# A change to a kernel

A Trainium2 kernel in Tile. Each change is traced through the code before it is run; then its result is given, and at the end why.

## The inputs

From the reference program:

~~~python
kernel_name = 'mk_adaln_d2_jaxref_r4_a226e6'
~~~

The reference program's inputs, by name, type and shape:

~~~text
L0_attn_x: float32 [8, 1024, 256]
L0_attn_W_query: float32 [256, 256]
L0_attn_W_key: float32 [256, 256]
L0_attn_W_value: float32 [256, 256]
L0_attn_W_proj: float32 [256, 256]
L0_attn_b_proj: float32 [256]
L0_ffn_W_r: float32 [256, 256]
L0_ffn_W_k: float32 [256, 256]
L0_ffn_W_v: float32 [256, 256]
L0_ffn_mu_r: float32 [256]
L0_ffn_mu_k: float32 [256]
L0_c: float32 [8, 256]
L0_wmod: float32 [256, 1536]
L1_attn_Wq: float32 [256, 256]
L1_attn_Wk: float32 [256, 256]
L1_attn_Wv: float32 [256, 256]
L1_attn_Wo: float32 [256, 256]
L1_ffn_W: float32 [256, 256]
L1_ffn_b: float32 [256]
L1_ffn_lora_down: float32 [4, 100]
L1_ffn_lora_up: float32 [50, 4]
L1_ffn_down_aux: float32 [100, 256]
L1_ffn_up_aux: float32 [256, 50]
L1_c: float32 [8, 256]
L1_wmod: float32 [256, 1536]
~~~

## The kernel

This version passes the check below.

~~~python
from contextlib import ExitStack
import numpy as np
import concourse.bass as bass
import concourse.tile as tile
from concourse import mybir
from concourse._compat import with_exitstack
from concourse.masks import make_identity
F32 = mybir.dt.float32
F32R = mybir.dt.float32r
BF16 = mybir.dt.bfloat16
AF = mybir.ActivationFunctionType
ALU = mybir.AluOpType
B, T, D, H, DH = 8, 1024, 256, 16, 16
P = 128
NB = T // P
NBIG = -3.0e38
VW = 17
PRIO = 0
HB, YB, PTB, LAG, PAB, SMB = 4, 6, 3, 1, 3, 4
@with_exitstack
def kernel_body(
    ctx: ExitStack,
    tc: tile.TileContext,
    x_in,
    wq0, wk0, wv0, wp0, bp0,
    wr0, wkf0, wvf0, mur0, muk0,
    ct0, wmod0,
    wq1, wk1, wv1, wo1,
    wf1, bf1, ldT, luT, daux, uauxT,
    ct1, wmod1,
    rows, ones, rope,
    out,
    units=None,
):
    nc = tc.nc
    PE, ACT, DVE, POOL, SP = nc.tensor, nc.scalar, nc.vector, nc.gpsimd, nc.sync
    cp = ctx.enter_context(tc.tile_pool(name="cp", bufs=1))
    wp = ctx.enter_context(tc.tile_pool(name="wp", bufs=2))
    sp = ctx.enter_context(tc.tile_pool(name="sp", bufs=2))
    ps = ctx.enter_context(tc.tile_pool(name="ps", bufs=1, space=bass.MemoryType.PSUM))
    dp = ctx.enter_context(tc.tile_pool(name="dp", bufs=1, space=bass.MemoryType.DRAM))
    def pa(name):
        return ps.tile([P, 512], F32, tag="pa", name=name, bufs=PAB)
    ident = cp.tile([P, P], F32, tag="ident", name="ident")
    make_identity(nc, ident)
    mask = cp.tile([P, T], BF16, tag="mask", name="mask")
    POOL.memset(mask, 0.0)
    POOL.affine_select(mask[:, T - P :], mask[:, T - P :], [[-1, P]], ALU.is_ge, NBIG,
                       base=0, channel_multiplier=1)
    pw = cp.tile([P, 4], F32, tag="pw", name="pw")
    POOL.memset(pw, -0.5)
    NROW, MROW = 52, 52
    scr = {}
    for l in range(2):
        for i in range(2):
            for n in "qk":
                t = dp.tile([4, 2, NROW, 2, T], F32R, tag=f"scr{n}{l}{i}", name=f"scr{n}{l}{i}")
                POOL.dma_start(t[:, :, 0:4], rows[l, "qk".index(n)])
                scr[l, i, n] = t
    augt = []
    for i in range(3):
        q = cp.tile([P, 2, T], F32R, tag=f"augq{i}", name=f"augq{i}")
        k = cp.tile([P, 2, T], F32R, tag=f"augk{i}", name=f"augk{i}")
        POOL.dma_start(k[MROW::64], ones)
        augt.append((q, k))
    vt = []
    for i in range(2):
        v = cp.tile([P, NB, 288], F32, tag=f"vt{i}", name=f"vt{i}")
        POOL.memset(v, 0.0)
        DVE.memset(v[:, :, 0 : H * VW].rearrange("p j (h w) -> p j h w", w=VW)[:, :, :, 16:17], 1.0)
        vt.append(v)
    x1 = [dp.tile([T, D], F32, tag=f"x1_{b}", name=f"x1_{b}") for b in range(B)]
    modT, gates = {}, {}
    def modulation(l, ct, wmod):
        c = cp.tile([P, 2, B], F32, tag="mod_c", name=f"mod_c{l}")
        SP.dma_start(c, ct.rearrange("(k p) b -> p k b", p=P))
        e = cp.tile([P, 2, B], F32, tag="mod_e", name=f"mod_e{l}")
        ACT.activation(e, c, AF.Exp, scale=-1.0)
        DVE.tensor_scalar(e, e, 1.0, None, ALU.add)
        DVE.reciprocal(e, e)
        s = cp.tile([P, 2, B], F32, tag="mod_s", name=f"mod_s{l}")
        DVE.tensor_tensor(s, c, e, ALU.mult)
        m = cp.tile([P, 4, 2, B], F32, tag=f"modT{l}", name=f"modT{l}")
        g = cp.tile([B, 2, D], F32, tag=f"gates{l}", name=f"gates{l}")
        wm = wmod.rearrange("(k p) n -> p k n", p=P)
        fslot = {0: 0, 1: 1, 3: 2, 4: 3}
        for ch in range(6):
            w = sp.tile([P, 2, D], F32, tag="wst", name=f"wmod{l}_{ch}")
            SP.dma_start(w, wm[:, :, ch * D : (ch + 1) * D])
            p = pa(f"pmod{l}_{ch}")
            if ch in fslot:
                for f in range(2):
                    for k in range(2):
                        PE.matmul(p[:, f * B : (f + 1) * B], w[:, k, f * P : (f + 1) * P], s[:, k, :],
                                  start=(k == 0), stop=(k == 1))
                DVE.tensor_scalar(m[:, fslot[ch], :, :], p[:, 0 : 2 * B].rearrange("p (f b) -> p f b", f=2),
                                  1.0 if ch in (1, 4) else 0.0, None, ALU.add)
            else:
                for k in range(2):
                    PE.matmul(p[:B, :D], s[:, k, :], w[:, k, :], start=(k == 0), stop=(k == 1))
                gi = 0 if ch == 2 else 1
                a = sp.tile([B, D], F32, tag="gab", name=f"gab{l}_{ch}", bufs=1)
                gr = sp.tile([B, D], F32, tag="graw", name=f"graw{l}_{ch}", bufs=1)
                DVE.tensor_copy(gr, p[:B, :D])
                DVE.scalar_tensor_tensor(a, gr, -1.0, gr, ALU.mult, ALU.max)
                DVE.tensor_scalar(a, a, 0.25, None, ALU.max)
                sg = sp.tile([B, D], F32, tag="gsg", name=f"gsg{l}_{ch}", bufs=1)
                DVE.tensor_scalar(sg, gr, 0.0, 2.0, ALU.is_ge, ALU.mult)
                DVE.scalar_tensor_tensor(g[:, gi, :], sg, 1.0, a, ALU.subtract, ALU.mult)
        modT[l], gates[l] = m, g
    mu = cp.tile([P, 2, 2], F32, tag="mu", name="mu")
    SP.dma_start(mu[:, 0, :], mur0.rearrange("(k p) -> p k", p=P))
    SP.dma_start(mu[:, 1, :], muk0.rearrange("(k p) -> p k", p=P))
    def split(dst, src):
        DVE.tensor_copy(dst[:, 0], src)
        POOL.tensor_tensor(dst[:, 1], src, dst[:, 0].bitcast(F32), ALU.subtract)
    def weight(w, tag, name):
        raw = sp.tile([P, 2, D], F32, tag="wst", name=f"raw_{name}")
        SP.dma_start(raw, w.rearrange("(k p) n -> p k n", p=P))
        hl = wp.tile([P, 2, 2, D], F32R, tag=tag, name=f"w_{name}", bufs=1)
        split(hl, raw)
        return hl
    def gated(raw_src, g_bc, tag, name, scale=None, loaded=False):
        if loaded:
            raw = raw_src
        else:
            raw = sp.tile([P, 2, D], F32, tag="wst", name=f"rawg_{name}")
            SP.dma_start(raw, raw_src.rearrange("(k p) n -> p k n", p=P))
        wg = sp.tile([P, 2, D], F32, tag="wst", name=f"wg_{name}")
        gb = g_bc.unsqueeze(1).broadcast_to((P, 2, D))
        if scale is None:
            POOL.tensor_tensor(wg, raw, gb, ALU.mult)
        else:
            DVE.scalar_tensor_tensor(wg, raw, scale, gb, ALU.mult, ALU.mult)
        hl = wp.tile([P, 2, 2, D], F32R, tag=tag, name=f"wgs_{name}", bufs=1)
        split(hl, wg)
        return hl
    W = {}
    TERMS = ((0, 0), (0, 1), (1, 0))
    def layer_weights(l):
        if l == 0:
            W["q"], W["k"], W["v"] = (weight(w, t, f"{t}0") for w, t in ((wq0, "wq"), (wk0, "wk"), (wv0, "wv")))
        else:
            W["q"], W["k"], W["v"] = (weight(w, t, f"{t}1") for w, t in ((wq1, "wq"), (wk1, "wk"), (wv1, "wv")))
    def ffn_weights():
        W["r"], W["kf"] = weight(wr0, "wr", "r0"), weight(wkf0, "wkf", "kf0")
    wtot = cp.tile([P, 2, D], F32, tag="wtot", name="wtot")
    def lora_weight():
        ld = sp.tile([P, D], F32, tag="lw", name="ld", bufs=2)
        SP.dma_start(ld[:100, 0:4], ldT)
        da = sp.tile([P, D], F32, tag="lw", name="da", bufs=2)
        SP.dma_start(da[:100, :], daux)
        p1 = pa("p_l1")
        PE.matmul(p1[:4, :D], ld[:100, 0:4], da[:100, :], start=True, stop=True)
        t1 = sp.tile([P, D], F32, tag="lw", name="t1", bufs=2)
        DVE.tensor_copy(t1[:4, :], p1[:4, :D])
        lu = sp.tile([P, D], F32, tag="lw", name="lu", bufs=2)
        SP.dma_start(lu[:4, 0:50], luT)
        p2 = pa("p_l2")
        PE.matmul(p2[:50, :D], lu[:4, 0:50], t1[:4, :], start=True, stop=True)
        t2 = sp.tile([P, D], F32, tag="lw", name="t2", bufs=2)
        DVE.tensor_copy(t2[:50, :], p2[:50, :D])
        ua = sp.tile([P, D], F32, tag="lw", name="ua", bufs=2)
        SP.dma_start(ua[:50, :], uauxT)
        SP.dma_start(wtot, wf1.rearrange("(k p) n -> p k n", p=P))
        p3 = pa("p_l3")
        for k in range(2):
            PE.matmul(p3[:, k * D : (k + 1) * D], t2[:50, k * P : (k + 1) * P], ua[:50, :], start=True, stop=True)
        DVE.tensor_tensor(wtot, wtot, p3.rearrange("p (k n) -> p k n", k=2), ALU.add)
    bias_bc = {}
    def bias_load(l, src):
        t = cp.tile([P, D], F32, tag=f"bias{l}", name=f"bias{l}")
        SP.dma_start(t, src.partition_broadcast(P))
        bias_bc[l] = t
    def layernorm_T(l, which, b, xt, name, ys):
        st = sp.tile([P, 4, 6], F32, tag="st", name=f"st_{name}")
        mv = sp.tile([P, 4, 2], F32, tag="mv", name=f"mv_{name}")
        for j in range(4):
            DVE.bn_stats(st[:, j, :], xt[:, j, :])
            DVE.bn_aggr(mv[:, j, :], st[:, j, :])
        yield
        rs = sp.tile([P, 4], F32, tag="rs", name=f"rs_{name}")
        DVE.tensor_scalar(rs, mv[:, :, 1], 1e-5, None, ALU.add)
        POOL.tensor_tensor(rs, rs, pw, ALU.pow)
        nb = sp.tile([P, 4], F32, tag="nb", name=f"nb_{name}")
        DVE.scalar_tensor_tensor(nb, mv[:, :, 0], -1.0, rs, ALU.mult, ALU.mult)
        xn = sp.tile([P, 4, D], F32, tag="xn", name=f"xn_{name}", bufs=1)
        for j in range(4):
            ACT.activation(xn[:, j, :], xt[:, j, :], AF.Identity, scale=rs[:, j : j + 1], bias=nb[:, j : j + 1])
        yield
        for k in range(2):
            pt = pa(f"ptr_{name}_{k}")
            for j in range(4):
                PE.transpose(pt[:, j * P : (j + 1) * P], xn[:, j, k * P : (k + 1) * P], ident)
            ACT.activation(ys[k], pt, AF.Identity,
                           scale=modT[l][:, 2 * which + 1, k, b : b + 1],
                           bias=modT[l][:, 2 * which, k, b : b + 1])
            yield
    def split_T(ys, name):
        hl = []
        for k in range(2):
            h = sp.tile([P, 512], F32R, tag="h2", name=f"h_{name}_{k}", bufs=HB)
            DVE.tensor_copy(h, ys[k])
            lo = sp.tile([P, 512], F32R, tag="l2", name=f"l_{name}_{k}", bufs=HB)
            POOL.tensor_tensor(lo, ys[k], h.bitcast(F32), ALU.subtract)
            hl.append((h, lo))
        return hl
    def ytile(name):
        return sp.tile([P, 512], F32, tag="y2", name=name, bufs=YB)
    def proj_T(p, w, hl, m):
        with tc.high_priority(offset=PRIO):
            proj_T_(p, w, hl, m)
    def proj_T_(p, w, hl, m):
        n = 0
        for k in range(2):
            for wi, xi in TERMS:
                PE.matmul(p, w[:, wi, k, m * P : (m + 1) * P], hl[k][xi], start=(n == 0), stop=(n == 5))
                n += 1
    def proj_tok(p, w, hl, j):
        with tc.high_priority(offset=PRIO):
            proj_tok_(p, w, hl, j)
    def proj_tok_(p, w, hl, j):
        n = 0
        for k in range(2):
            for wi, xi in TERMS:
                PE.matmul(p, hl[k][xi][:, j * P : (j + 1) * P], w[:, wi, k, :], start=(n == 0), stop=(n == 5))
                n += 1
    def src_x(l, b):
        return x_in[b] if l == 0 else x1[b]
    def load_x(l, b, c, name):
        xt = sp.tile([P, 4, D], F32, tag="x", name=name, bufs=3)
        SP.dma_start(xt, src_x(l, b)[c * 512 : (c + 1) * 512, :].rearrange("(j p) d -> p j d", p=P))
        return xt
    def pre(u):
        l, b = divmod(u, B)
        if b == 0 or u == first:
            layer_weights(l)
            yield
        V = vt[u % 2]
        for c in range(2):
            tok = slice(c * 512, (c + 1) * 512)
            xt = load_x(l, b, c, f"xa_{u}_{c}")
            ys = [ytile(f"ya_{u}_{c}_{k}") for k in range(2)]
            yield from layernorm_T(l, 0, b, xt, f"a_{u}_{c}", ys)
            hl = split_T(ys, f"a_{u}_{c}")
            yield
            if l == 1:
                cs = sp.tile([P, 2, 512], F32, tag="sc", name=f"cs_{u}_{c}", bufs=1)
                SP.dma_start(cs, rope[:, :, tok].rearrange("s p t -> p s t"))
            for m in range(2):
                for n in ("q", "k"):
                    p = pa(f"p{n}_{u}_{c}_{m}")
                    proj_T(p, W[n], hl, m)
                    h = sp.tile([P, 512], F32R, tag="h2", name=f"{n}h_{u}_{c}_{m}", bufs=HB)
                    lo = sp.tile([P, 512], F32R, tag="l2", name=f"{n}l_{u}_{c}_{m}", bufs=HB)
                    if l == 0:
                        raw = ytile(f"raw{n}_{u}_{c}_{m}")
                        ACT.copy(raw, p)
                        DVE.tensor_copy(h, raw)
                        POOL.tensor_tensor(lo, raw, h.bitcast(F32), ALU.subtract)
                    else:
                        sw = ytile(f"sw{n}_{u}_{c}_{m}")
                        DVE.stream_shuffle(sw, p, SWAP)
                        t1 = ytile(f"rt{n}_{u}_{c}_{m}")
                        DVE.tensor_tensor(t1, p, cs[:, 0, :], ALU.mult)
                        POOL.tensor_tensor(sw, sw, cs[:, 1, :], ALU.mult)
                        POOL.tensor_tensor(t1, t1, sw, ALU.add)
                        ACT.copy(h, t1)
                        POOL.tensor_tensor(lo, t1, h.bitcast(F32), ALU.subtract)
                    dst = scr[l, u % 2, n].rearrange("g e r m t -> (g e) r m t")
                    for t, part in enumerate((h, lo, h) if n == "q" else (h, h, lo)):
                        SP.dma_start(dst[:, 4 + 16 * t : 20 + 16 * t, m, tok].bitcast(F32), part.bitcast(F32))
                    yield
            for jj in range(2):
                p = pa(f"pv_{u}_{c}_{jj}")
                for j2 in range(2):
                    proj_tok(p[:, j2 * D : (j2 + 1) * D], W["v"], hl, 2 * jj + j2)
                j0 = 4 * c + 2 * jj
                ACT.copy(
                    V[:, j0 : j0 + 2, 0 : H * VW].rearrange("p j (h w) -> p j h w", w=VW)[:, :, :, 0:DH],
                    p.rearrange("p (j h w) -> p j h w", j=2, w=DH),
                )
                yield
    AUG = {}
    def aug(u, g):
        l = u // B
        Q, K = AUG[u, g] = augt[len(AUG) % 3]
        for e in range(2):
            SP.dma_start(Q[64 * e : 64 * e + NROW].bitcast(F32), scr[l, u % 2, "q"][g, e].bitcast(F32))
            SP.dma_start(K[64 * e : 64 * e + NROW].bitcast(F32), scr[l, u % 2, "k"][g, e].bitcast(F32))
    def rowmax(u, g):
        kr = NROW
        Q, K = AUG[u, g]
        mx = sp.tile([P, 2, 2, 2, NB], F32, tag="mx", name=f"mx_{u}_{g}")
        for p in range(2):
            for i in range(NB):
                n = P * (i + 1)
                nh = 2 if n > 512 else 1
                w = n // nh
                for hf in range(nh):
                    sm = [ps.tile([P, 512], F32, tag="sm", name=f"sm_{u}_{g}_{p}_{i}_{e}_{hf}", bufs=SMB) for e in range(2)]
                    for e in range(2):
                        PE.matmul(sm[e][:, :w], Q[64 * e : 64 * e + kr, p, i * P : (i + 1) * P],
                                  K[64 * e : 64 * e + kr, p, hf * w : (hf + 1) * w], start=True, stop=True)
                    for e in range(2):
                        dump = sp.tile([P, 512], BF16, tag="dump", name=f"dump_{u}_{g}_{p}_{i}_{e}_{hf}")
                        m0 = T - n + hf * w
                        DVE.tensor_tensor_reduce(dump[:, :w], sm[e][:, :w], mask[:, m0 : m0 + w], -1.0, 3.0e38,
                                                 ALU.add, ALU.min, mx[:, hf, e, p, i : i + 1])
                yield
        for e in range(2):
            DVE.tensor_tensor(mx[:, 0, e, :, 4:NB], mx[:, 0, e, :, 4:NB], mx[:, 1, e, :, 4:NB], ALU.min)
        pt = pa(f"pmx_{u}_{g}")
        PE.transpose(pt[:32, :P], mx[:, 0].rearrange("q e p i -> q (e p i)"), ident)
        mt = sp.tile([32, P], F32R, tag="mt", name=f"mt_{u}_{g}")
        DVE.tensor_copy(mt, pt[:32, :P])
        SP.dma_start(Q[kr::64].rearrange("e p (i f) -> e (p i) f", f=P).bitcast(F32), mt.bitcast(F32))
    CTX, ANCHOR = {}, [None]
    def attend(u, g):
        kr = NROW + 1
        Q, K = AUG[u, g]
        V = vt[u % 2]
        if g == 0:
            CTX[u] = dp.tile([2, 4, P, 512], F32, tag="ctx", name=f"ctx_{u}", bufs=2)
        pend = []
        def flush(pv, c, j, off, pt):
            for i4 in (3, 2, 1, 0):
                h = 8 * (i4 % 2) + 2 * g + i4 // 2
                PE.matmul(pv[32 * i4 : 32 * i4 + 32, off:512], V[:, j, VW * h : VW * h + 32],
                          pt[:, i4, 0 : 512 - off], start=(j == 0), stop=(j == 4 * c + 3))
            if j == 4 * c + 3:
                cu = sp.tile([P, 512], F32, tag="cu", name=f"cu_{u}_{g}_{c}", bufs=2)
                ACT.copy(cu, pv)
                SP.dma_start(CTX[u][c, g], cu)
        for c in range(2):
            pv = ps.tile([P, 512], F32, tag="pv", name=f"pvo_{u}_{g}_{c}", bufs=1)
            for j in range(4 * c + 4):
                off = max(0, P * j - 512 * c)
                w = 512 - off
                pt = sp.tile([P, 4, 512], F32, tag="pt", name=f"pt_{u}_{g}_{c}_{j}", bufs=PTB)
                n = 2 if w <= 256 else 1
                for p0 in range(0, 2, n):
                    st = [pa(f"st_{u}_{g}_{c}_{j}_{p0}_{e}") for e in range(2)]
                    for p in range(p0, p0 + n):
                        for e in range(2):
                            ANCHOR[0] = PE.matmul(
                                      st[e][:, (p - p0) * w : (p - p0 + 1) * w],
                                      K[64 * e : 64 * e + kr, p, j * P : (j + 1) * P],
                                      Q[64 * e : 64 * e + kr, p, 512 * c + off : 512 * c + 512], start=True, stop=True)
                    for e in range(2):
                        ACT.activation(pt[:, 2 * e + p0 : 2 * e + p0 + n, :w],
                                       st[e][:, : n * w].rearrange("k (p q) -> k p q", p=n), AF.Exp, scale=0.25)
                if P * j >= 512 * c:
                    POOL.affine_select(pt[:, :, 0:P], pt[:, :, 0:P], [[0, 4], [1, P]], ALU.is_ge, 0.0,
                                       base=0, channel_multiplier=-1)
                pend.append((pv, c, j, off, pt))
                if len(pend) > LAG:
                    flush(*pend.pop(0))
                yield
        for args in pend:
            flush(*args)
    CARRY = {}
    def post(u):
        l, b = divmod(u, B)
        rec = sp.tile([P, P], F32, tag="rec", name=f"rec_{u}")
        SP.dma_start(rec, CTX[u].rearrange("c g (i r) (a f) -> (c g i) r a f", r=32, f=P)[:, 16])
        DVE.reciprocal(rec, rec)
        rdr = dp.tile([32, 512], F32, tag="rdr", name=f"rdr_{u}", bufs=2)
        SP.dma_start(rdr.rearrange("h (a f) -> (h a) f", f=P), rec)
        g_bc = sp.tile([P, 2, D], F32, tag="gbc", name=f"gbc_{u}", bufs=1)
        SP.dma_start(g_bc, gates[l][b : b + 1].rearrange("b (o a) d -> b o a d", o=1).broadcast_to((1, P, 2, D)))
        if l == 0:
            wo = gated(wp0, g_bc[:, 0], "wo", f"p_{u}")
            wf = gated(wvf0, g_bc[:, 1], "wf", f"v_{u}", scale=0.5)
        else:
            wo = gated(wo1, g_bc[:, 0], "wo", f"o_{u}")
            wf = gated(wtot, g_bc[:, 1], "wf", f"f_{u}", loaded=True)
        bb = sp.tile([P, D], F32, tag="bb", name=f"bb_{u}", bufs=1)
        POOL.tensor_tensor(bb, bias_bc[l], g_bc[:, l], ALU.mult)
        yield
        carry = None
        for c in range(2):
            ctx_n = []
            for p in range(2):
                cx = ytile(f"cx_{u}_{c}_{p}")
                SP.dma_start(cx, CTX[u][c].rearrange("g (e p r) t -> p (g e) r t", p=2, r=32)[p, :, 0:DH])
                rb = ytile(f"rb_{u}_{c}_{p}")
                SP.dma_start(rb, rdr.rearrange("(c g e p) t -> c p (g e) t", c=2, g=4, e=2)[c, p]
                             .rearrange("h (o t) -> h o t", o=1).broadcast_to((8, DH, 512)))
                POOL.tensor_tensor(rb, cx, rb, ALU.mult)
                ctx_n.append(rb)
            yield
            hl = split_T(ctx_n, f"c_{u}_{c}")
            yield
            xt = load_x(l, b, c, f"xb_{u}_{c}")
            POOL.tensor_tensor(xt, xt, bb.unsqueeze(1).broadcast_to((P, 4, D)), ALU.add) if l == 0 else None
            for jj in range(2):
                p = pa(f"po_{u}_{c}_{jj}")
                for j2 in range(2):
                    proj_tok(p[:, j2 * D : (j2 + 1) * D], wo, hl, 2 * jj + j2)
                xs = xt[:, 2 * jj : 2 * jj + 2, :].rearrange("p j d -> p (j d)")
                DVE.tensor_tensor(xs, xs, p, ALU.add)
                yield
            ys = [ytile(f"yf_{u}_{c}_{k}") for k in range(2)]
            yield from layernorm_T(l, 1, b, xt, f"f_{u}_{c}", ys)
            if l == 0:
                new = sp.tile([P, 2, 1], F32, tag="carry", name=f"carry_{u}_{c}")
                for k in range(2):
                    ACT.copy(new[:, k, :], ys[k][:, 511:512])
                ds_ = []
                for k in range(2):
                    d = ytile(f"d_{u}_{c}_{k}")
                    DVE.tensor_tensor(d[:, 1:512], ys[k][:, 1:512], ys[k][:, 0:511], ALU.subtract)
                    if c == 0:
                        DVE.tensor_copy(d[:, 0:1], ys[k][:, 0:1])
                    else:
                        DVE.tensor_tensor(d[:, 0:1], ys[k][:, 0:1], carry[:, k, :], ALU.subtract)
                    ds_.append(d)
                carry = new
                yield
                mixed = []
                for s_ in range(2):
                    mixed.append([])
                    for k in range(2):
                        h = sp.tile([P, 512], F32R, tag="h2", name=f"mh_{u}_{c}_{s_}_{k}", bufs=HB)
                        lo = sp.tile([P, 512], F32R, tag="l2", name=f"ml_{u}_{c}_{s_}_{k}", bufs=HB)
                        t = ds_[k] if s_ == 1 else ytile(f"mx_{u}_{c}_{k}")
                        DVE.scalar_tensor_tensor(t, ds_[k], mum1[:, s_, k : k + 1], ys[k], ALU.mult, ALU.add)
                        DVE.tensor_copy(h, t)
                        POOL.tensor_tensor(lo, t, h.bitcast(F32), ALU.subtract)
                        mixed[s_].append((h, lo))
                    yield
                    if s_ == 0:
                        sig = sp.tile([P, 4, D], F32, tag="sc", name=f"sig_{u}_{c}", bufs=1)
                        for jj in range(2):
                            p = pa(f"pr_{u}_{c}_{jj}")
                            for j2 in range(2):
                                proj_tok(p[:, j2 * D : (j2 + 1) * D], W["r"], mixed[0], 2 * jj + j2)
                            ACT.activation(sig[:, 2 * jj : 2 * jj + 2, :], p.rearrange("p (j d) -> p j d", j=2),
                                           AF.Tanh, scale=0.5)
                            yield
                kas = []
                for m in range(2):
                    p = pa(f"pk_{u}_{c}_{m}")
                    proj_T(p, W["kf"], mixed[1], m)
                    kr_ = ytile(f"kr_{u}_{c}_{m}")
                    ACT.activation(kr_, p, AF.Relu)
                    POOL.tensor_tensor(kr_, kr_, kr_, ALU.mult)
                    kas.append(kr_)
                    yield
                hl = split_T(kas, f"k_{u}_{c}")
                yield
                for jj in range(2):
                    p = pa(f"pf_{u}_{c}_{jj}")
                    for j2 in range(2):
                        proj_tok(p[:, j2 * D : (j2 + 1) * D], wf, hl, 2 * jj + j2)
                    xs = xt[:, 2 * jj : 2 * jj + 2, :].rearrange("p j d -> p (j d)")
                    ss = sig[:, 2 * jj : 2 * jj + 2, :].rearrange("p j d -> p (j d)")
                    DVE.scalar_tensor_tensor(ss, ss, 1.0, p, ALU.add, ALU.mult)
                    POOL.tensor_tensor(xs, xs, ss, ALU.add)
                    yield
                SP.dma_start(x1[b][c * 512 : (c + 1) * 512, :].rearrange("(j p) d -> p j d", p=P), xt)
            else:
                hl = split_T(ys, f"f_{u}_{c}")
                POOL.tensor_tensor(xt, xt, bb.unsqueeze(1).broadcast_to((P, 4, D)), ALU.add)
                yield
                for jj in range(2):
                    p = pa(f"pf_{u}_{c}_{jj}")
                    for j2 in range(2):
                        proj_tok(p[:, j2 * D : (j2 + 1) * D], wf, hl, 2 * jj + j2)
                    xs = xt[:, 2 * jj : 2 * jj + 2, :].rearrange("p j d -> p (j d)")
                    DVE.tensor_tensor(xs, xs, p, ALU.add)
                    yield
                SP.dma_start(out[b, c * 512 : (c + 1) * 512, :].rearrange("(j p) d -> p j d", p=P), xt)
    SWAP = [(i // 16) * 16 + (i % 16 + 8) % 16 for i in range(32)]
    seq = list(range(2 * B)) if units is None else units
    first = seq[0]
    modulation(0, ct0, wmod0)
    modulation(1, ct1, wmod1)
    mum1 = cp.tile([P, 2, 2], F32, tag="mum1", name="mum1")
    DVE.tensor_scalar(mum1, mu, -1.0, None, ALU.add)
    bias_load(0, bp0)
    bias_load(1, bf1)
    def run(gen):
        n = 0
        for _ in gen:
            n += 1
        return n
    def chain(*gens):
        for g_ in gens:
            if g_ is not None:
                yield from g_
    run(pre(first))
    ffn_weights()
    lora_weight()
    aug(first, 0)
    run(rowmax(first, 0))
    LEAD = 16
    PINM, PINS = False, True
    POST0, POST1, PRE0, PRE1 = 22, 52, 2, 22
    NPIECE = {("pre", 0): 22, ("pre", 1): 22, ("post", 0): 37, ("post", 1): 23}
    class Stream:
        def __init__(self, gen, t0, t1, n, pin):
            self.pin = pin
            self.gen, self.t0, self.t1, self.n, self.done, self.live = gen, t0, t1, n, 0, True
        def advance(self, t):
            if self.pin and ANCHOR[0] is not None:
                with tc.issue_after(ANCHOR[0].ins):
                    self.emit(t)
            else:
                self.emit(t)
        def emit(self, t):
            want = (t + 1 - self.t0) * self.n / (self.t1 - self.t0) if t + 1 < self.t1 else 10**9
            while self.live and self.done < want:
                if next(self.gen, 0) is None:
                    self.done += 1
                else:
                    self.live = False
    def mstream(u, g):
        aug(u, g)
        yield
        yield from rowmax(u, g)
    streams = []
    for s, u in enumerate(seq):
        for g in range(4):
            t = 48 * s + 12 * g - LEAD
            if s or g:
                streams.append(Stream(mstream(u, g), t, t + 12, 17, PINM))
        if s > 0:
            streams.append(Stream(post(seq[s - 1]), 48 * s + POST0, 48 * s + POST1, NPIECE["post", seq[s - 1] // B], PINS))
        if s + 1 < len(seq):
            streams.append(Stream(pre(seq[s + 1]), 48 * s + PRE0, 48 * s + PRE1, NPIECE["pre", seq[s + 1] // B], PINS))
    streams.sort(key=lambda x: x.t0)
    for st in streams:
        if st.t0 < 0:
            st.t0, st.t1 = 0, max(st.t1, 4)
    t = 0
    for u in seq:
        for g in range(4):
            for _ in attend(u, g):
                for st in streams:
                    if st.live and st.t0 <= t:
                        st.advance(t)
                t += 1
    for st in streams:
        run(st.gen)
    run(post(seq[-1]))
def _rows():
    sl = (2.0 ** (-8.0 * np.arange(1, H + 1, dtype=np.float32) / np.float32(H))).astype(np.float32)
    m, ex = np.frexp(sl.astype(np.float64))
    hi = np.ldexp(np.round(m * 4096.0) / 4096.0, ex)
    lo = sl.astype(np.float64) - hi
    pos = np.arange(T, dtype=np.float64)
    a = np.zeros((2, 2, 4, 2, 4, 2, T), np.float64)
    for g in range(4):
        for e in range(2):
            for p in range(2):
                h = 8 * p + 2 * g + e
                for r, s in ((0, hi[h]), (2, lo[h])):
                    a[0, 0, g, e, r, p] = s
                    a[0, 0, g, e, r + 1, p] = -pos
                    a[0, 1, g, e, r, p] = pos
                    a[0, 1, g, e, r + 1, p] = s
    return a.astype(np.float32)
def _rope():
    inv = (np.float32(1.0) / np.float32(10000.0) ** (np.arange(0, DH, 2, dtype=np.float32) / np.float32(DH))).astype(np.float32)
    fr = np.outer(np.arange(T, dtype=np.float32), inv).astype(np.float32)
    emb = np.concatenate([fr, fr], axis=-1)
    cos, sin = np.cos(emb).T, np.sin(emb).T
    sin = sin * np.where(np.arange(DH) < DH // 2, -1.0, 1.0)[:, None]
    return np.ascontiguousarray(np.stack([np.tile(cos, (8, 1)), np.tile(sin, (8, 1))]).astype(np.float32))
def _consts():
    return ("rows", _rows()), ("ones", np.ones((2, 2, T), np.float32)), ("rope", _rope())
_INS = [
    ("x_in", "L0_attn_x", False),
    ("wq0", "L0_attn_W_query", False), ("wk0", "L0_attn_W_key", False), ("wv0", "L0_attn_W_value", False),
    ("wp0", "L0_attn_W_proj", False), ("bp0", "L0_attn_b_proj", False),
    ("wr0", "L0_ffn_W_r", True), ("wkf0", "L0_ffn_W_k", True), ("wvf0", "L0_ffn_W_v", True),
    ("mur0", "L0_ffn_mu_r", False), ("muk0", "L0_ffn_mu_k", False),
    ("ct0", "L0_c", True), ("wmod0", "L0_wmod", False),
    ("wq1", "L1_attn_Wq", True), ("wk1", "L1_attn_Wk", True), ("wv1", "L1_attn_Wv", True), ("wo1", "L1_attn_Wo", True),
    ("wf1", "L1_ffn_W", True), ("bf1", "L1_ffn_b", False),
    ("ldT", "L1_ffn_lora_down", True), ("luT", "L1_ffn_lora_up", True),
    ("daux", "L1_ffn_down_aux", False), ("uauxT", "L1_ffn_up_aux", True),
    ("ct1", "L1_c", True), ("wmod1", "L1_wmod", False),
]
def kernel(**inputs):
    import concourse.bacc as bacc
    from concourse.bass_utils import run_bass_kernel_spmd
    nc = bacc.Bacc("TRN2", target_bir_lowering=False, num_devices=1)
    arrays, args = {}, []
    for arg, name, flip in _INS:
        a = np.asarray(inputs[name])
        a = np.ascontiguousarray(a.T if flip else a)
        arrays[f"in_{arg}_dram"] = a
        args.append(nc.dram_tensor(f"in_{arg}_dram", a.shape, mybir.dt.from_np(a.dtype), kind="ExternalInput").ap())
    for arg, a in _consts():
        arrays[f"in_{arg}_dram"] = a
        args.append(nc.dram_tensor(f"in_{arg}_dram", a.shape, F32, kind="ExternalInput").ap())
    args.append(nc.dram_tensor("out_0_dram", (B, T, D), F32, kind="ExternalOutput").ap())
    with tile.TileContext(nc, schedule_with_timeline_sim=True) as tc:
        kernel_body(tc, *args)
    r = run_bass_kernel_spmd(nc, [arrays], core_ids=[0])
    return r.results[0]["out_0_dram"]
~~~

## The check

Each version is built for the chip and then run in the instruction-level simulator with its race detector on. The run must end, and the outputs must be finite and agree with the reference within bounds. A version can fail by a data race, a semaphore race, a deadlock, NaN or inf, wrong values, a read of memory that it has not written, or a refusal by the build. The simulator fills memory that was never written with NaN and refuses most reads of bytes that still belong to an earlier tile. Tile gives a tile its slot at its first write; tiles of one tag take their slots in the order in which the code first writes them, while other ready work may be reordered; a deadlock over slots is found when the kernel is built.

## Change 1, to the kernel above

~~~diff
--- before.py
+++ after.py
@@ -16,6 +16,7 @@
 NBIG = -3.0e38
 VW = 17
 PRIO = 0
+HACT = False
 HB, YB, PTB, LAG, PAB, SMB = 4, 6, 3, 1, 3, 4
 @with_exitstack
 def kernel_body(
@@ -41,6 +42,8 @@
     dp = ctx.enter_context(tc.tile_pool(name="dp", bufs=1, space=bass.MemoryType.DRAM))
     def pa(name):
         return ps.tile([P, 512], F32, tag="pa", name=name, bufs=PAB)
+    def small(name):
+        return sp.tile([P, D], F32, tag="small", name=name, bufs=2)
     ident = cp.tile([P, P], F32, tag="ident", name="ident")
     make_identity(nc, ident)
     mask = cp.tile([P, T], BF16, tag="mask", name="mask")
@@ -50,64 +53,61 @@
     pw = cp.tile([P, 4], F32, tag="pw", name="pw")
     POOL.memset(pw, -0.5)
     NROW, MROW = 52, 52
-    scr = {}
-    for l in range(2):
-        for i in range(2):
-            for n in "qk":
-                t = dp.tile([4, 2, NROW, 2, T], F32R, tag=f"scr{n}{l}{i}", name=f"scr{n}{l}{i}")
-                POOL.dma_start(t[:, :, 0:4], rows[l, "qk".index(n)])
-                scr[l, i, n] = t
-    augt = []
-    for i in range(3):
-        q = cp.tile([P, 2, T], F32R, tag=f"augq{i}", name=f"augq{i}")
-        k = cp.tile([P, 2, T], F32R, tag=f"augk{i}", name=f"augk{i}")
-        POOL.dma_start(k[MROW::64], ones)
-        augt.append((q, k))
-    vt = []
-    for i in range(2):
-        v = cp.tile([P, NB, 288], F32, tag=f"vt{i}", name=f"vt{i}")
-        POOL.memset(v, 0.0)
-        DVE.memset(v[:, :, 0 : H * VW].rearrange("p j (h w) -> p j h w", w=VW)[:, :, :, 16:17], 1.0)
-        vt.append(v)
+    scr = {(l, i, n): dp.tile([4, 2, NROW, 2, T], F32R, tag=f"scr{n}{l}{i}", name=f"scr{n}{l}{i}")
+           for l in range(2) for i in range(2) for n in "qk"}
+    def init_rows(l, i):
+        for n in "qk":
+            POOL.dma_start(scr[l, i, n][:, :, 0:4], rows[l, "qk".index(n)])
+    qt = [cp.tile([P, 2, T], F32R, tag=f"qt{i}", name=f"qt{i}") for i in range(3)]
+    kt = [cp.tile([P, 2, T], F32R, tag=f"kt{i}", name=f"kt{i}") for i in range(2)]
+    kz = [cp.tile([P, 2, T], F32R, tag=f"kz{i}", name=f"kz{i}") for i in range(2)]
+    vt = [cp.tile([P, NB, 288], F32, tag=f"vt{i}", name=f"vt{i}") for i in range(2)]
+    def init_q(i):
+        for e in range(2):
+            DVE.memset(qt[i][64 * e + 32 : 64 * e + 64].bitcast(F32), 0.0)
+    def init_k(i):
+        POOL.memset(kz[i].bitcast(F32), 0.0)
+        POOL.dma_start(kt[i][MROW::64], ones)
+    def init_v(i):
+        POOL.memset(vt[i], 0.0)
+        DVE.memset(vt[i][:, :, 0 : H * VW].rearrange("p j (h w) -> p j h w", w=VW)[:, :, :, 16:17], 1.0)
     x1 = [dp.tile([T, D], F32, tag=f"x1_{b}", name=f"x1_{b}") for b in range(B)]
-    modT, gates = {}, {}
-    def modulation(l, ct, wmod):
-        c = cp.tile([P, 2, B], F32, tag="mod_c", name=f"mod_c{l}")
+    modT, gates, silu = {}, {}, {}
+    def mod_start(l, ct):
+        c = cp.tile([P, 2, B], F32, tag=f"mod_c{l}", name=f"mod_c{l}")
         SP.dma_start(c, ct.rearrange("(k p) b -> p k b", p=P))
-        e = cp.tile([P, 2, B], F32, tag="mod_e", name=f"mod_e{l}")
+        e = cp.tile([P, 2, B], F32, tag=f"mod_e{l}", name=f"mod_e{l}")
         ACT.activation(e, c, AF.Exp, scale=-1.0)
         DVE.tensor_scalar(e, e, 1.0, None, ALU.add)
         DVE.reciprocal(e, e)
-        s = cp.tile([P, 2, B], F32, tag="mod_s", name=f"mod_s{l}")
-        DVE.tensor_tensor(s, c, e, ALU.mult)
-        m = cp.tile([P, 4, 2, B], F32, tag=f"modT{l}", name=f"modT{l}")
-        g = cp.tile([B, 2, D], F32, tag=f"gates{l}", name=f"gates{l}")
-        wm = wmod.rearrange("(k p) n -> p k n", p=P)
+        DVE.tensor_tensor(c, c, e, ALU.mult)
+        silu[l] = c
+        modT[l] = cp.tile([P, 4, 2, B], F32, tag=f"modT{l}", name=f"modT{l}")
+        gates[l] = dp.tile([B, 2, D], F32, tag=f"gates{l}", name=f"gates{l}")
+    def mod_part(l, wmod, ch):
+        s, m = silu[l], modT[l]
+        w = sp.tile([P, 2, D], F32, tag="wst", name=f"wmod{l}_{ch}")
+        SP.dma_start(w, wmod.rearrange("(k p) n -> p k n", p=P)[:, :, ch * D : (ch + 1) * D])
+        p = pa(f"pmod{l}_{ch}")
         fslot = {0: 0, 1: 1, 3: 2, 4: 3}
-        for ch in range(6):
-            w = sp.tile([P, 2, D], F32, tag="wst", name=f"wmod{l}_{ch}")
-            SP.dma_start(w, wm[:, :, ch * D : (ch + 1) * D])
-            p = pa(f"pmod{l}_{ch}")
-            if ch in fslot:
-                for f in range(2):
-                    for k in range(2):
-                        PE.matmul(p[:, f * B : (f + 1) * B], w[:, k, f * P : (f + 1) * P], s[:, k, :],
-                                  start=(k == 0), stop=(k == 1))
-                DVE.tensor_scalar(m[:, fslot[ch], :, :], p[:, 0 : 2 * B].rearrange("p (f b) -> p f b", f=2),
-                                  1.0 if ch in (1, 4) else 0.0, None, ALU.add)
-            else:
+        if ch in fslot:
+            for f in range(2):
                 for k in range(2):
-                    PE.matmul(p[:B, :D], s[:, k, :], w[:, k, :], start=(k == 0), stop=(k == 1))
-                gi = 0 if ch == 2 else 1
-                a = sp.tile([B, D], F32, tag="gab", name=f"gab{l}_{ch}", bufs=1)
-                gr = sp.tile([B, D], F32, tag="graw", name=f"graw{l}_{ch}", bufs=1)
-                DVE.tensor_copy(gr, p[:B, :D])
-                DVE.scalar_tensor_tensor(a, gr, -1.0, gr, ALU.mult, ALU.max)
-                DVE.tensor_scalar(a, a, 0.25, None, ALU.max)
-                sg = sp.tile([B, D], F32, tag="gsg", name=f"gsg{l}_{ch}", bufs=1)
-                DVE.tensor_scalar(sg, gr, 0.0, 2.0, ALU.is_ge, ALU.mult)
-                DVE.scalar_tensor_tensor(g[:, gi, :], sg, 1.0, a, ALU.subtract, ALU.mult)
-        modT[l], gates[l] = m, g
+                    PE.matmul(p[:, f * B : (f + 1) * B], w[:, k, f * P : (f + 1) * P], s[:, k, :],
+                              start=(k == 0), stop=(k == 1))
+            DVE.tensor_scalar(m[:, fslot[ch], :, :], p[:, 0 : 2 * B].rearrange("p (f b) -> p f b", f=2),
+                              1.0 if ch in (1, 4) else 0.0, None, ALU.add)
+        else:
+            for k in range(2):
+                PE.matmul(p[:B, :D], s[:, k, :], w[:, k, :], start=(k == 0), stop=(k == 1))
+            g = small(f"gate{l}_{ch}")[:B]
+            DVE.tensor_copy(g, p[:B, :D])
+            a = small(f"gabs{l}_{ch}")[:B]
+            DVE.scalar_tensor_tensor(a, g, -1.0, g, ALU.mult, ALU.max)
+            DVE.tensor_scalar(a, a, 0.25, None, ALU.max)
+            DVE.tensor_scalar(g, g, 0.0, 2.0, ALU.is_ge, ALU.mult)
+            DVE.scalar_tensor_tensor(g, g, 1.0, a, ALU.subtract, ALU.mult)
+            SP.dma_start(gates[l][:, 0 if ch == 2 else 1, :], g)
     mu = cp.tile([P, 2, 2], F32, tag="mu", name="mu")
     SP.dma_start(mu[:, 0, :], mur0.rearrange("(k p) -> p k", p=P))
     SP.dma_start(mu[:, 1, :], muk0.rearrange("(k p) -> p k", p=P))
@@ -120,12 +120,9 @@
         hl = wp.tile([P, 2, 2, D], F32R, tag=tag, name=f"w_{name}", bufs=1)
         split(hl, raw)
         return hl
-    def gated(raw_src, g_bc, tag, name, scale=None, loaded=False):
-        if loaded:
-            raw = raw_src
-        else:
-            raw = sp.tile([P, 2, D], F32, tag="wst", name=f"rawg_{name}")
-            SP.dma_start(raw, raw_src.rearrange("(k p) n -> p k n", p=P))
+    def gated(raw_src, g_bc, tag, name, scale=None):
+        raw = sp.tile([P, 2, D], F32, tag="wst", name=f"rawg_{name}")
+        SP.dma_start(raw, raw_src.rearrange("(k p) n -> p k n", p=P))
         wg = sp.tile([P, 2, D], F32, tag="wst", name=f"wg_{name}")
         gb = g_bc.unsqueeze(1).broadcast_to((P, 2, D))
         if scale is None:
@@ -144,29 +141,31 @@
             W["q"], W["k"], W["v"] = (weight(w, t, f"{t}1") for w, t in ((wq1, "wq"), (wk1, "wk"), (wv1, "wv")))
     def ffn_weights():
         W["r"], W["kf"] = weight(wr0, "wr", "r0"), weight(wkf0, "wkf", "kf0")
-    wtot = cp.tile([P, 2, D], F32, tag="wtot", name="wtot")
+    wtot = dp.tile([D, D], F32, tag="wtot", name="wtot")
     def lora_weight():
-        ld = sp.tile([P, D], F32, tag="lw", name="ld", bufs=2)
+        ld = small("ld")
         SP.dma_start(ld[:100, 0:4], ldT)
-        da = sp.tile([P, D], F32, tag="lw", name="da", bufs=2)
+        da = small("da")
         SP.dma_start(da[:100, :], daux)
         p1 = pa("p_l1")
         PE.matmul(p1[:4, :D], ld[:100, 0:4], da[:100, :], start=True, stop=True)
-        t1 = sp.tile([P, D], F32, tag="lw", name="t1", bufs=2)
+        t1 = small("t1")
         DVE.tensor_copy(t1[:4, :], p1[:4, :D])
-        lu = sp.tile([P, D], F32, tag="lw", name="lu", bufs=2)
+        lu = small("lu")
         SP.dma_start(lu[:4, 0:50], luT)
         p2 = pa("p_l2")
         PE.matmul(p2[:50, :D], lu[:4, 0:50], t1[:4, :], start=True, stop=True)
-        t2 = sp.tile([P, D], F32, tag="lw", name="t2", bufs=2)
+        t2 = small("t2")
         DVE.tensor_copy(t2[:50, :], p2[:50, :D])
-        ua = sp.tile([P, D], F32, tag="lw", name="ua", bufs=2)
+        ua = small("ua")
         SP.dma_start(ua[:50, :], uauxT)
-        SP.dma_start(wtot, wf1.rearrange("(k p) n -> p k n", p=P))
+        wt = sp.tile([P, 2, D], F32, tag="wst", name="wt")
+        SP.dma_start(wt, wf1.rearrange("(k p) n -> p k n", p=P))
         p3 = pa("p_l3")
         for k in range(2):
             PE.matmul(p3[:, k * D : (k + 1) * D], t2[:50, k * P : (k + 1) * P], ua[:50, :], start=True, stop=True)
-        DVE.tensor_tensor(wtot, wtot, p3.rearrange("p (k n) -> p k n", k=2), ALU.add)
+        DVE.tensor_tensor(wt, wt, p3.rearrange("p (k n) -> p k n", k=2), ALU.add)
+        SP.dma_start(wtot.rearrange("(k p) n -> p k n", p=P), wt)
     bias_bc = {}
     def bias_load(l, src):
         t = cp.tile([P, D], F32, tag=f"bias{l}", name=f"bias{l}")
@@ -200,7 +199,10 @@
         hl = []
         for k in range(2):
             h = sp.tile([P, 512], F32R, tag="h2", name=f"h_{name}_{k}", bufs=HB)
-            DVE.tensor_copy(h, ys[k])
+            if HACT:
+                ACT.copy(h, ys[k])
+            else:
+                DVE.tensor_copy(h, ys[k])
             lo = sp.tile([P, 512], F32R, tag="l2", name=f"l_{name}_{k}", bufs=HB)
             POOL.tensor_tensor(lo, ys[k], h.bitcast(F32), ALU.subtract)
             hl.append((h, lo))
@@ -233,7 +235,7 @@
         return xt
     def pre(u):
         l, b = divmod(u, B)
-        if b == 0 or u == first:
+        if b == 0 and u != first:
             layer_weights(l)
             yield
         V = vt[u % 2]
@@ -281,18 +283,25 @@
                     p.rearrange("p (j h w) -> p j h w", j=2, w=DH),
                 )
                 yield
-    AUG = {}
+    QK = {}
     def aug(u, g):
-        l = u // B
-        Q, K = AUG[u, g] = augt[len(AUG) % 3]
+        n = len(QK)
+        Q, K = QK[u, g] = qt[n % 3], kt[n % 2]
         for e in range(2):
-            SP.dma_start(Q[64 * e : 64 * e + NROW].bitcast(F32), scr[l, u % 2, "q"][g, e].bitcast(F32))
-            SP.dma_start(K[64 * e : 64 * e + NROW].bitcast(F32), scr[l, u % 2, "k"][g, e].bitcast(F32))
+            SP.dma_start(Q[64 * e : 64 * e + NROW].bitcast(F32), scr[u // B, u % 2, "q"][g, e].bitcast(F32))
+        return Q, K
     def rowmax(u, g):
-        kr = NROW
-        Q, K = AUG[u, g]
+        Q, K = aug(u, g)
+        src = scr[u // B, u % 2, "k"]
         mx = sp.tile([P, 2, 2, 2, NB], F32, tag="mx", name=f"mx_{u}_{g}")
         for p in range(2):
+            Z = kz[p]
+            for e in range(2):
+                SP.dma_start(Z[64 * e : 64 * e + NROW, e].bitcast(F32), src[g, e, :, p].bitcast(F32))
+            if p == 1:
+                for e in range(2):
+                    SP.dma_start(K[64 * e : 64 * e + NROW].bitcast(F32), src[g, e].bitcast(F32))
+            yield
             for i in range(NB):
                 n = P * (i + 1)
                 nh = 2 if n > 512 else 1
@@ -300,8 +309,8 @@
                 for hf in range(nh):
                     sm = [ps.tile([P, 512], F32, tag="sm", name=f"sm_{u}_{g}_{p}_{i}_{e}_{hf}", bufs=SMB) for e in range(2)]
                     for e in range(2):
-                        PE.matmul(sm[e][:, :w], Q[64 * e : 64 * e + kr, p, i * P : (i + 1) * P],
-                                  K[64 * e : 64 * e + kr, p, hf * w : (hf + 1) * w], start=True, stop=True)
+                        PE.matmul(sm[e][:, :w], Q[:, p, i * P : (i + 1) * P], Z[:, e, hf * w : (hf + 1) * w],
+                                  start=True, stop=True)
                     for e in range(2):
                         dump = sp.tile([P, 512], BF16, tag="dump", name=f"dump_{u}_{g}_{p}_{i}_{e}_{hf}")
                         m0 = T - n + hf * w
@@ -314,11 +323,11 @@
         PE.transpose(pt[:32, :P], mx[:, 0].rearrange("q e p i -> q (e p i)"), ident)
         mt = sp.tile([32, P], F32R, tag="mt", name=f"mt_{u}_{g}")
         DVE.tensor_copy(mt, pt[:32, :P])
-        SP.dma_start(Q[kr::64].rearrange("e p (i f) -> e (p i) f", f=P).bitcast(F32), mt.bitcast(F32))
+        SP.dma_start(Q[MROW::64].rearrange("e p (i f) -> e (p i) f", f=P).bitcast(F32), mt.bitcast(F32))
     CTX, ANCHOR = {}, [None]
     def attend(u, g):
         kr = NROW + 1
-        Q, K = AUG[u, g]
+        Q, K = QK[u, g]
         V = vt[u % 2]
         if g == 0:
             CTX[u] = dp.tile([2, 4, P, 512], F32, tag="ctx", name=f"ctx_{u}", bufs=2)
@@ -360,26 +369,32 @@
         for args in pend:
             flush(*args)
     CARRY = {}
-    def post(u):
+    def post(u, halves=False):
         l, b = divmod(u, B)
-        rec = sp.tile([P, P], F32, tag="rec", name=f"rec_{u}")
-        SP.dma_start(rec, CTX[u].rearrange("c g (i r) (a f) -> (c g i) r a f", r=32, f=P)[:, 16])
-        DVE.reciprocal(rec, rec)
         rdr = dp.tile([32, 512], F32, tag="rdr", name=f"rdr_{u}", bufs=2)
-        SP.dma_start(rdr.rearrange("h (a f) -> (h a) f", f=P), rec)
+        def reciprocals(c0, c1):
+            n = 64 * (c1 - c0)
+            rec = sp.tile([P, P], F32, tag="rec", name=f"rec_{u}_{c0}")[:n]
+            SP.dma_start(rec, CTX[u][c0:c1].rearrange("c g (i r) (a f) -> (c g i) r a f", r=32, f=P)[:, 16])
+            DVE.reciprocal(rec, rec)
+            SP.dma_start(rdr[16 * c0 : 16 * c1].rearrange("h (a f) -> (h a) f", f=P), rec)
+        if not halves:
+            reciprocals(0, 2)
         g_bc = sp.tile([P, 2, D], F32, tag="gbc", name=f"gbc_{u}", bufs=1)
-        SP.dma_start(g_bc, gates[l][b : b + 1].rearrange("b (o a) d -> b o a d", o=1).broadcast_to((1, P, 2, D)))
+        SP.dma_start(g_bc, gates[l][b].partition_broadcast(P))
         if l == 0:
             wo = gated(wp0, g_bc[:, 0], "wo", f"p_{u}")
             wf = gated(wvf0, g_bc[:, 1], "wf", f"v_{u}", scale=0.5)
         else:
             wo = gated(wo1, g_bc[:, 0], "wo", f"o_{u}")
-            wf = gated(wtot, g_bc[:, 1], "wf", f"f_{u}", loaded=True)
+            wf = gated(wtot, g_bc[:, 1], "wf", f"f_{u}")
         bb = sp.tile([P, D], F32, tag="bb", name=f"bb_{u}", bufs=1)
         POOL.tensor_tensor(bb, bias_bc[l], g_bc[:, l], ALU.mult)
         yield
         carry = None
         for c in range(2):
+            if halves:
+                reciprocals(c, c + 1)
             ctx_n = []
             for p in range(2):
                 cx = ytile(f"cx_{u}_{c}_{p}")
@@ -475,12 +490,7 @@
     SWAP = [(i // 16) * 16 + (i % 16 + 8) % 16 for i in range(32)]
     seq = list(range(2 * B)) if units is None else units
     first = seq[0]
-    modulation(0, ct0, wmod0)
-    modulation(1, ct1, wmod1)
     mum1 = cp.tile([P, 2, 2], F32, tag="mum1", name="mum1")
-    DVE.tensor_scalar(mum1, mu, -1.0, None, ALU.add)
-    bias_load(0, bp0)
-    bias_load(1, bf1)
     def run(gen):
         n = 0
         for _ in gen:
@@ -490,10 +500,37 @@
         for g_ in gens:
             if g_ is not None:
                 yield from g_
+    def setup():
+        init_v(1)
+        for i in range(1, 3):
+            init_q(i)
+        for ch in (2, 3, 4, 5):
+            mod_part(0, wmod0, ch)
+            yield
+        DVE.tensor_scalar(mum1, mu, -1.0, None, ALU.add)
+        bias_load(0, bp0)
+        bias_load(1, bf1)
+        ffn_weights()
+        yield
+        init_rows(0, 1)
+        for i in range(2):
+            init_rows(1, i)
+        mod_start(1, ct1)
+        for ch in range(6):
+            mod_part(1, wmod1, ch)
+            yield
+        lora_weight()
+        yield
+    init_v(0)
+    init_q(0)
+    for i in range(2):
+        init_k(i)
+    mod_start(0, ct0)
+    layer_weights(0)
+    for ch in (1, 0):
+        mod_part(0, wmod0, ch)
+    init_rows(0, 0)
     run(pre(first))
-    ffn_weights()
-    lora_weight()
-    aug(first, 0)
     run(rowmax(first, 0))
     LEAD = 16
     PINM, PINS = False, True
@@ -517,15 +554,13 @@
                 else:
                     self.live = False
     def mstream(u, g):
-        aug(u, g)
-        yield
         yield from rowmax(u, g)
-    streams = []
+    streams = [Stream(setup(), 0, 24, 12, False)]
     for s, u in enumerate(seq):
         for g in range(4):
             t = 48 * s + 12 * g - LEAD
             if s or g:
-                streams.append(Stream(mstream(u, g), t, t + 12, 17, PINM))
+                streams.append(Stream(mstream(u, g), t, t + 12, 18, PINM))
         if s > 0:
             streams.append(Stream(post(seq[s - 1]), 48 * s + POST0, 48 * s + POST1, NPIECE["post", seq[s - 1] // B], PINS))
         if s + 1 < len(seq):
@@ -544,7 +579,7 @@
                 t += 1
     for st in streams:
         run(st.gen)
-    run(post(seq[-1]))
+    run(post(seq[-1], True))
 def _rows():
     sl = (2.0 ** (-8.0 * np.arange(1, H + 1, dtype=np.float32) / np.float32(H))).astype(np.float32)
     m, ex = np.frexp(sl.astype(np.float64))
~~~

### Trace

1. The diff, in order.
   - `HACT = False` and `small(name)`, tag "small", 2 bufs of 1 KiB.
   - `augt` becomes `qt` (3), `kt` (2) and `kz` (2), with `init_rows`, `init_q`, `init_k` and `init_v`.
   - `modulation` splits into `mod_start` and `mod_part`; gates move to DRAM.
   - `gated` always loads; `wtot` moves to DRAM; `lora_weight` uses `small`.
   - `split_T` gains an ACT branch; `pre` skips weights for `first`.
   - `aug` loads Q only. `rowmax` loads Z and K and multiplies over all 128 partitions. The max row goes through `MROW`.
   - `attend` looks up `QK`; `post` gains `halves`; `g_bc` uses `partition_broadcast`.
   - `setup()` becomes a stream; the prologue is reordered; `mstream` has 18 pieces.

2. Space. `[P,2,T]` F32R is 8 KiB per partition. The tiles go from 6 (48 KiB) to 7 (56 KiB). Gone are `wtot` at 2 KiB, two gates at 4 KiB, and `gab`, `graw`, `gsg` at 3 KiB. "small" replaces "lw" at the same size. The modulation tiles go from 3 x 64 B to 4 x 64 B. The net is about 1 KiB less, so there is no growth.

3. `small` slots in `mod_part(0, wmod0, 2)`: `g` takes one, `a` the other. The next gate waits for the DMA of the first `g` to DRAM. In `lora_weight` the order is ld, da, t1, lu, t2, ua. t1 reuses ld's slot and is written after the p1 matmul, since it copies p1. lu takes da's slot, t2 takes t1's after p2, and ua takes lu's after p2. No cycle arises.

4. HACT is False, so `DVE.tensor_copy(h, ys[k])` still runs. Nothing changes there.

5. Weights for `first`: `layer_weights(0)` is called before `run(pre(first))`, and units is None, so first = 0. Unit 8 has b = 0 and gets layer 1 from `pre`. `modT[0]` slots 1 and 0 are written by `ch in (1, 0)` before `pre(first)` reads them. `init_rows(0, 0)` precedes the first load of `scr[0,0,*]`.

6. Does the 128-row product give the same scores? Z = `kz[p]` is zeroed whole by `POOL.memset(kz[i].bitcast(F32), 0.0)`. The DMAs then fill `Z[64e : 64e+52, e]`. In plane e=0, rows 52..127 are zero; in plane e=1, rows 0..63 and 116..127 are zero. The product is right provided that every partition of Q is finite, because 0 x NaN is NaN. Stale maxima at row 52 are finite and meet zero.

7. Who writes Q rows 52..63 and 116..127? The DMA in `aug` covers rows 0..51 and 64..115. The only other writers are `Q[MROW::64]` at the end of `rowmax` (rows 52 and 116) and `init_q`, which zeroes rows 32..63 and 96..127. `init_q` must therefore come before both the load and the matmuls. For qt[0], `init_q(0)` stands in the prologue before `run(rowmax(first, 0))`, so n = 0 is sound.

8. For qt[1], `init_q(1)` is inside `setup()`. Is `setup` advanced before `mstream(0, 1)`? The list begins with `Stream(setup(), 0, 24, 12, False)`, t0 = 0. For s=0, g=1, `t = 48*0 + 12*1 - 16` = -4. For g=2 it is 8, and for `pre(1)` it is 2. Then `streams.sort(key=lambda x: x.t0)` runs, and only afterwards does the loop `if st.t0 < 0` clip -4 to 0. The order is thus mstream(0,1), then setup, then pre(1).

9. Run t = 0. After the first yield of `attend(0, 0)`, the loop takes mstream(0,1) with t0 = 0, t1 = max(8, 4) = 8, n = 18. `want` = 1 x 18/8 = 2.25, so three pieces are emitted.
   - Piece 1: `aug(0,1)` has n = 1, Q = qt[1]; DMAs write rows 0..51 and 64..115; Z for p=0 is loaded.
   - Piece 2: i = 0, w = 128; both matmuls read `Q[:, 0, 0:128]`, all 128 partitions.
   - Piece 3: i = 1, the same over columns 128..255.

   Only then does setup advance, with `want` = 12/24 = 0.5, one piece: `init_v(1)`, `init_q(1)`, `init_q(2)`, `mod_part(0, wmod0, 2)`.

10. Could the scheduler move the memset ahead of these matmuls? Dependencies follow the order in which the code emits them. The memset overlaps partitions that the matmul reads and the DMA wrote, so it is a write after a read and is held behind both. The matmuls of pieces 2 and 3 therefore read rows 52..63 and 116..127 of qt[1] while nothing has written them. The "cp" pool has one slot per tag, and no earlier tile owned these bytes, so they hold the NaN fill.

11. Result of the read: each output column sums 0 x NaN over those rows, so `sm[e][:, :128]` is NaN for both e. DVE reads this in `tensor_tensor_reduce`, whose result goes to `mx`, the transpose and Q row 52, which feeds the Exp in `attend(0, 1)`. Even if the NaN were absorbed, `init_q(1)` afterwards zeroes rows 32..51 and 96..115 of the loaded Q. These hold part of the second high copy and the low part, so later scores would be off too.

12. qt[2]: `mstream(0,2)` starts at t = 8, after setup's first piece at t = 0, so it is initialised. `vt[1]` is initialised by setup at t=0, before `pre(1)` at t = 2. `modT[1]` and `wtot` are complete by t = 24, well before unit 8.

13. Gates before `post(0)`: it starts at 48 + 22 = 70 and setup has ended. The `g_bc` shape is P x 2 x D from `gates[l][b]`. With `halves`, n = 64 and 16 x 4 = 64 rows agree. The count for `rowmax` is 2 + 16 yields = 18, matching the stream.

14. kz reuse: Z for the next group is loaded after the matmuls of the prior one in code order. K = kt[n % 2] for n+2 is reloaded only at p = 1 of that stream, and tile tracking orders it behind the reads of `attend`. This closes.

15. Weighing: the fault of steps 8 to 11 is certain on every schedule and arises at the second group of the first unit. Its cause is a read of unwritten partitions. The unwritten bytes were never another tile's, so no refusal over ownership applies, and what shows is the NaN fill turning up in the score matmul. The forecast is a NaN on the way, with an unwritten-memory report as the near alternative. The overwritten Q rows rank behind.

Verdict before the run: it produces NaN or inf (chance of passing: 4 in 100).

### Result

The version read memory that it had not written, or went out of bounds.

~~~text
RuntimeError: Attempt to read data for sbuf tensor qt1_90 (id: 10) accessed memory that's partially uninitialized
~~~

## Trying a fix

Steps 7 to 10 found it: `qt1_90` in the message is, by its name, qt[1], and "partially uninitialized" fits rows 52..63 and 116..127, read in `rowmax(0, 1)` before `setup()` reaches `init_q(1)`. The repair moves that call to the prologue.

~~~diff
--- before.py
+++ after.py
@@ -503,6 +503,5 @@
     def setup():
         init_v(1)
-        for i in range(1, 3):
-            init_q(i)
+        init_q(2)
         for ch in (2, 3, 4, 5):
             mod_part(0, wmod0, ch)
@@ -524,4 +523,5 @@
     init_v(0)
     init_q(0)
+    init_q(1)
     for i in range(2):
         init_k(i)
~~~

All 128 rows of qt[1] are now defined before its load and matmuls, and no late memset wipes loaded rows. qt[2] is zeroed at t = 0 and first loaded at t = 8. No tile is added. For kt reuse, the load of group n falls near t = 12n - 10, after `attend` of group n - 2 ends at 12n - 12. A later fault, so far hidden, in `setup` or the halved `post` remains the risk. Chance of passing: 90 in 100.

The patched version passed the check.

The pass confirms that the zeroing of qt[1] was missing before its reads. The patch cures the fault and gives up only that memset's place in `setup()`. Clipping `st.t0` before the sort is another place, not run. The forecast's "All 128 rows of qt[1] are now defined before its load" is false: the memset defines 32..63 and 96..127, and the load supplies the others before the matmuls. The patched version was not run on a chip.

## Why change 1 failed

The deciding rule, that a read of unwritten bytes can fail a version, comes from the check and the message. Before the change the score matmuls read only `Q[64 * e : 64 * e + kr, ...]`, so the gaps were never operands.

A chip would be harmed too (not run): by the code's order the late memset zeroes loaded rows 32..51 and 96..115, which later score matmuls read.

The trace in hindsight. The cause was right, but the predicted form was not: a NaN was forecast and the read itself was refused.

Steps 8 and 9 decided it; -4, 2.25, three pieces and 0.5 recount correctly.

Step 15 is false in "what shows is the NaN fill turning up in the score matmul": the message reports a refused read. Its near alternative was the actual outcome.

Step 11 is false in "`sm[e][:, :128]` is NaN for both e": the simulator refused the read, so no such product was seen. It is false also in "part of the second high copy": q rows 36..51 are the whole of that copy, and rows 32..35 are the last four of the low part.

The result settles that the unwritten rows were reached. It does not show the wipe named in step 11, which the patched version does not have.

To carry over. When a matmul is widened to all partitions and relies on zeroed gaps, check that the zeroing is emitted before the first read of each rotating buffer, and before the first load too where the zeroed rows overlap the loaded ones, following the real stream order, here a sort made before negative start times are clipped.
